# A change to a kernel

A Trainium2 kernel in raw Bass. Each change is traced through the code before it is run; then its result is given, and at the end why.

## The inputs

From the reference program:

~~~python
kernel_name = 'mk_hybrid_d1_jaxref_r8_52dbc0'
~~~

The reference program's inputs, by name, type and shape:

~~~text
L0_attn_a_x: float32 [4, 1024, 128]
L0_attn_a_Wq: float32 [128, 128]
L0_attn_a_Wk: float32 [128, 128]
L0_attn_a_Wv: float32 [128, 128]
L0_attn_a_Wo: float32 [128, 128]
L0_attn_b_ln_g: float32 [128]
L0_attn_b_ln_b: float32 [128]
L0_attn_b_W_in: float32 [128, 512]
L0_attn_b_conv_w: float32 [256, 4]
L0_attn_b_conv_b: float32 [256]
L0_attn_b_W_xp: float32 [256, 40]
L0_attn_b_W_dt: float32 [8, 256]
L0_attn_b_b_dt: float32 [256]
L0_attn_b_A_log: float32 [256, 16]
L0_attn_b_D_param: float32 [256]
L0_attn_b_W_out: float32 [256, 128]
L0_attn_b_res_scale: float32 [1]
L0_ffn_k0: bool [256, 512]
L0_ffn_k1: bool [512, 512]
L0_ffn_k2: bool [512, 128]
L0_ffn_s0: float32 []
L0_ffn_s1: float32 []
L0_ffn_s2: float32 []
~~~

## The kernel

This version passes the check below. Parts that the changes do not touch are left out, as marked.

~~~python
from contextlib import ExitStack
import numpy as np
import concourse.bass as bass
from concourse import mybir
F32 = mybir.dt.float32
BF16 = mybir.dt.bfloat16
F16 = mybir.dt.float16
U8 = mybir.dt.uint8
ALU = mybir.AluOpType
ACT = mybir.ActivationFunctionType
AX = mybir.AxisListType
NB, T, C, NH, HD = 4, 1024, 128, 16, 8
E2, NS, KC, RK = 2, 16, 4, 8
EPS = 1e-5
NEG = -1e30
# ... lines 16 to 22 stand in the diff
def constants():
    out = np.zeros((128, NCONST + 3 * 512), np.float32)
    def put(name, a):
        at, n = CONST[name]
        out[: a.shape[0], at:at + n] = a.reshape(a.shape[0], n)
    p = np.arange(128)
    put("ident", np.eye(128, dtype=np.float32))
    q, k = np.arange(32)[:, None], np.arange(64)[None, :]
    win = np.where((k <= q + 32) & (k >= q + 1), 0.0, NEG)
    first = np.where((k <= q + 32) & (k >= q + 1) & (k >= 32), 0.0, NEG)
    r, c = np.arange(32)[:, None], np.arange(32)[None, :]
    stride = np.where((r // 16 == c // 16) & (c % 16 < r % 16), 0.0, NEG)
    head = np.concatenate([first, win] * 4, 1)
    rest = np.concatenate([win] * 8, 1)
# ... lines 37 to 46 stand in the diff
UNITS = [(kind, g, kk) for kind, g in GROUPS for kk in range(2 if kind else 4)]
# ... lines 48 to 55 stand in the diff
NCORE = NM * NR
def channels(r):
    return r // 16, r % 4, r % 16 // 4
# ... lines 59 to 71 stand in the diff
        att(-3.6, "aln_s", b)
        att(-2.8, "aqk_t", b)
        att(-2.7, "aap_p", b)
        att(-2.4, "aqk_s", b)
        for g in range(2):
# ... lines 77 to 102 stand in the diff
        ffn(0.0, "fln_v")
        ffn(1.0, "fln_p")
        ffn(2.0, "fln_t")
# ... lines 106 to 118 left out
    for m in range(NM):
# ... lines 120 to 134 left out
        for eb in range(2):
            at = 7.4 + 3.8 * eb
# ... lines 137 to 156 left out
        for eb in range(2):
            at = 32 * m + 16 * eb
# ... lines 159 to 163 left out
def hybrid_block(nc, ins, out):
    ctx = ExitStack()
    with ctx:
        def sb(name, shape, dt=F32):
            return ctx.enter_context(nc.sbuf_tensor(name, shape, dt))
        def sem(name):
            return ctx.enter_context(nc.semaphore(name))
        banks = [ctx.enter_context(nc.psum_tensor(f"ps{i}", [128, 512], F32)) for i in range(8)]
        dtd = [nc.dram_tensor(f"dtd{i}", (256, 512), F32, kind="Internal").ap() for i in range(2)]
        bcd = [nc.dram_tensor(f"bcd{i}", (32, 512), F32, kind="Internal").ap() for i in range(2)]
        cst = sb("cst", [128, NCONST])
# ... lines 175 to 181 stand in the diff
        X = sb("X", [128, NB * 8, C])
        WT = sb("WT", [128, 4, 128])
# ... lines 184 to 200 left out
        ND = 10
        D = sb("d", [128, ND, 512])
        mraw0 = D[:, 0:2, :].rearrange("p a n -> p (a n)")
        mraw1 = D[:, 2:4, :].rearrange("p a n -> p (a n)")
        cwr = D[:, 4:6, :].rearrange("p a n -> p (a n)")
        kraw = D[:, 6:8, :].rearrange("p a n -> p (a n)").bitcast(U8)
        k0r = kraw[:, 0:1024].rearrange("p (a n) -> p a n", a=2)
        k1r = kraw[:, 1024:3072].rearrange("p (a n) -> p a n", a=4)
        k2r = kraw[:, 3072:3584].rearrange("p (a n) -> p a n", a=4)
# ... lines 210 to 215 stand in the diff
        aP = LNA[:, :, :].rearrange("p a n -> p (a n)")
        LNF = sb("lnf", [128, 4, C])
        LNM = sb("lnm", [128, 4, C])
        aT = sb("aT", [128, 32 + T])
# ... lines 220 to 238 stand in the diff
        xnT = sb("xnT", [128, 4 + 512])
        none = sb("none", [128, 4])
# ... lines 241 to 249 left out
        l_x = [sem(f"l_x{b}") for b in range(NB)]
        l_cst, l_m0, l_m1, l_s, l_wu, l_win, l_cw = (sem(n) for n in ("l_cst", "l_m0", "l_m1", "l_s", "l_wu", "l_win", "l_cw"))
        l_w = sem("l_w")
        l_k0, l_k1, l_k2 = (sem(n) for n in ("l_k0", "l_k1", "l_k2"))
# ... lines 254 to 266 stand in the diff
        t_mz, s_mz, t_mu, s_mu, s_silu = (sem(n) for n in ("t_mz", "s_mz", "t_mu", "s_mu", "s_silu"))
        t_mx, s_mx, t_md, s_md, v_md, p_md, s_sp, v_sp = (sem(n) for n in ("t_mx", "s_mx", "t_md", "s_md", "v_md", "p_md", "s_sp", "v_sp"))
        t_bb, s_da, v_dr, v_sc, p_hl, p_cm, t_y, v_yg, p_gt, t_mo, v_mo = (
            sem(n) for n in ("t_bb", "s_da", "v_dr", "v_sc", "p_hl", "p_cm", "t_y", "v_yg", "p_gt", "t_mo", "v_mo"))
        V_MASK, V_SEL, V_FFN, V_WK, V_AN, V_ONES, V_END = 2, 7, 17, 18, 19, 31, 33
        emptied = {}
        class Ring:
            def __init__(self, which):
                self.which, self.n = which, 0
            def turn(self, eng, *by):
                k = self.which[self.n % len(self.which)]
                self.n += 1
                for s, v in emptied.get(k, ()):
                    eng.wait_ge(s, v)
                emptied[k] = by
                return banks[k]
        bank_of = {}
# ... lines 284 to 288 left out
        def _(eng):
# ... lines 290 to 343 left out
            def dt8_d(u):
# ... lines 345 to 347 left out
                if u == 0:
                    eng.wait_ge(v_set, V_END)
                    eng.wait_ge(t_al, 1)
# ... lines 351 to 353 left out
                eng.dma_start(D[:, u % ND, :], dtd[m % 2][e:e + 8, :].unsqueeze(1).to_broadcast((8, 16, 512))).then_inc(l_d[u % ND], 16)
            def store_d(b):
                eng.wait_ge(v_fx, FFN_AT[b, 2, 1] + 1)
                eng.dma_start(out[b].rearrange("(i p) c -> p i c", p=128), X[:, 8 * b:8 * b + 8, :]).then_inc(l_out, 16)
            mine = {"mx_d": mx_d, "dt_d": dt_d, "split_d": split_d, "dt8_d": dt8_d, "store_d": store_d}
            for name, at in plan:
                if name in mine:
                    mine[name](*at)
            eng.wait_ge(l_out, 16 * NB)
        @block.tensor
        def _(eng):
            def turn(*by):
# ... lines 366 to 375 stand in the diff
            def aln_t(b):
                for h in range(2):
                    bank = bank_of["aln", b, h] = turn((s_aat, 2 * b + h + 1))
# ... lines 379 to 382 left out
            def aqk_t(b):
                if b == 0:
                    eng.wait_ge(s_wt, 1)
                eng.wait_ge(s_aat, 2 * b + 2)
                for h in range(2):
                    for i in range(2):
                        n = 4 * b + 2 * h + i
                        bank = bank_of["aqk", b, h, i] = turn((s_aqk, n + 1))
                        eng.matmul(bank[:, :], WT[:, i, :], aT[:, 32 + 512 * h:544 + 512 * h], start=True, stop=True).then_inc(t_aqk, 1)
            def aval_t(b, gi):
                kind, g = GROUPS[gi]
# ... lines 394 to 406 left out
            def asc_t(b, u):
                kind, g, kk = UNITS[u]
                U, gi = NU * b + u, group_of(u)
                nw = 4 if kind else 2
# ... lines 411 to 430 left out
            def atr_t(b, u):
                U = NU * b + u
                bank = bank_of["tr", b, u] = turn((s_pt, U + 1))
                eng.wait_ge(s_exp, U + 1)
                sx = Sx[U % 2]
                for k in range(4):
                    t = eng.transpose(bank[:, 128 * k:128 * k + 128], sx[:, 128 * k:128 * k + 128], ident)
                t.then_inc(t_at, 1)
            def apv_t(b, u):
                kind, g, kk = UNITS[u]
                U, gi = NU * b + u, group_of(u)
                nw = 4 if kind else 2
                ng = 8 // nw
                V, pt = (V1, V2)[kind][g % 2], PT[U % 2]
                if U == 0:
                    eng.wait_ge(v_set, V_ONES)
                eng.wait_ge(s_av, 8 * b + gi + 1)
# ... lines 448 to 483 stand in the diff
                bank = bank_of["fln", i] = turn((v_ffa, i + 1))
                eng.wait_ge(p_fno, i + 1)
                for k in range(4):
                    t = eng.transpose(bank[:, 128 * k:128 * k + 128], LNF[:, k, :], ident)
                t.then_inc(t_ftr, 1)
            def fl1_t(f, mo):
                i = FFN_AT[f]
                if i == 0 and mo == 0:
                    eng.wait_ge(v_set, V_FFN)
# ... lines 493 to 498 left out
            def fl2_t(f, mo):
# ... lines 500 to 508 left out
            def fl3_t(f):
# ... lines 510 to 576 left out
            def mout_t(m):
# ... lines 578 to 580 left out
                bank = bank_of["mo", m] = turn((v_mo, m + 1))
                eng.wait_ge(p_gt, 2 * m + 2)
                for k in range(4):
                    for eb in range(2):
# ... lines 585 to 592 stand in the diff
                if name in mine:
                    mine[name](*at)
        @block.vector
        def _(eng):
            mk_ = masks[:, :, :].rearrange("p a n -> p (a n)")
            eng.wait_ge(l_m0, 16)
            eng.tensor_copy(mk_[:, 0:1024], mraw0).then_inc(v_set, 1)
            eng.wait_ge(l_m1, 16)
            eng.tensor_copy(mk_[:, 1024:1536], mraw1[:, 0:512]).then_inc(v_set, 1)
            eng.wait_ge(l_cst, 16)
            for k in range(4):
                eng.tensor_copy(e4[:, 32 * k:32 * k + 32], ident[:, 0:32]).then_inc(v_set, 1)
            eng.tensor_copy(dsel[:, :, :].rearrange("p a (i n) -> p (a i) n", n=NS), e32[0:96, :].unsqueeze(2).to_broadcast((96, 32, NS))).then_inc(v_set, 1)
            eng.wait_ge(l_s, 48)
            eng.tensor_scalar(sgn[:, 0:3], s3, 0.0, None, ALU.is_gt).then_inc(v_set, 1)
            eng.tensor_scalar(sgn[:, 3:6], s3, 0.0, None, ALU.is_lt).then_inc(v_set, 1)
# ... lines 609 to 611 left out
            eng.tensor_tensor(fsc[:, 0:3], sgn[:, 0:3], s3, ALU.mult).then_inc(v_set, 1)
            eng.tensor_scalar(sgn[:, 3:4], sgn[:, 0:1], 2.0, None, ALU.mult).then_inc(v_set, 1)
            eng.tensor_scalar(sgn[:, 4:5], sgn[:, 1:2], 0.125, None, ALU.mult).then_inc(v_set, 1)
            eng.wait_ge(l_k0, 16)
            eng.tensor_tensor(kt, k0r[:, 0, :], k0r[:, 1, :], ALU.subtract).then_inc(v_set, 1)
            eng.wait_ge(v_set, 14)
            eng.tensor_scalar(w0[:, :], kt, sgn[:, 3:4], None, ALU.mult).then_inc(v_set, 1)
            eng.wait_ge(l_k1, 16)
            eng.tensor_scalar(w1[:, :, :].rearrange("p a n -> p (a n)"), kraw[:, 1024:3072],
                              0.5, sgn[:, 4:5], ALU.subtract, ALU.mult).then_inc(v_set, 1)
            eng.wait_ge(l_k2, 16)
            eng.tensor_scalar(w2[:, :, :].rearrange("p a n -> p (a n)"), kraw[:, 3072:3584],
                              2.0, 1.0, ALU.mult, ALU.subtract).then_inc(v_set, 1)
            cwv = cwr.rearrange("p (e k) -> p k e", k=KC)
            eng.wait_ge(l_wu, 16)
            eng.wait_ge(l_cw, 16)
# ... lines 628 to 638 stand in the diff
            def stats(name, src, n, st_sem, ag_sem, done):
                st, mv, _ = LN[name]
# ... lines 641 to 645 left out
            def aln_v(b):
                eng.wait_ge(l_x[b], 16)
                if b:
                    eng.wait_ge(p_ars, 4 * b - 1)
                    eng.wait_ge(v_aag, 8 * b)
# ... lines 651 to 714 stand in the diff
                eng.wait_ge(t_jo, J + 1)
                eng.wait_ge(p_ano, 2 * b + 2)
                eng.tensor_tensor(xv, bank_of["jo", b, g][:, 0:256], xv, ALU.add).then_inc(v_jx, 1)
            def fln_v(f):
                (b, which, h), i = f, FFN_AT[f]
                if which == 1:
                    eng.wait_ge(v_jx, 4 * b + 2 * h + 2)
# ... lines 722 to 777 left out
            def scan_v(u):
# ... lines 779 to 784 left out
                eng.tensor_tensor_scan(d, d, bank_of["gb", u][:, :], hl[:, r:r + 1] if m % 2 else 0.0, ALU.mult, ALU.add).then_inc(v_sc, 1)
            def yev_v(m, eb):
# ... lines 787 to 790 left out
                eng.scalar_tensor_tensor(yg[:, eb, :], yg[:, eb, :], Dp[:, eb:eb + 1], bank_of["y", m, eb][:, :],
                                         ALU.mult, ALU.add).then_inc(v_yg, 1)
            def mout_v(m):
                b, h = m // 2, m % 2
                xv = X[:, 8 * b + 4 * h:8 * b + 4 * h + 4, :].rearrange("p a c -> p (a c)")
# ... lines 796 to 802 stand in the diff
                if name in mine:
                    mine[name](*at)
        @block.scalar
        def _(eng):
            eng.preload_act_table_set(TABLES)
            eng.wait_ge(t_wt, 1)
            eng.copy(WT[:, :, :].rearrange("p a n -> p (a n)"), bank_of["wt"][:, :]).then_inc(s_wt, 1)
            eng.wait_ge(t_al, 1)
            eng.activation(An[:, :], bank_of["al"][:, 0:32], ACT.Exp).then_inc(s_ap, 1)
            def aln_s(b):
                for h in range(2):
                    if b == h == 0:
                        eng.wait_ge(p_set, 2)
# ... lines 816 to 820 left out
            def aqk_s(b):
                if b == 0:
                    eng.wait_ge(p_set, 3)
                else:
                    eng.wait_ge(p_aqm, 8 * b)
                    eng.wait_ge(t_sc, NU * b)
                for h in range(2):
                    n = 4 * b + 2 * h
                    eng.wait_ge(t_aqk, n + 1)
                    eng.copy(QT[:, 512 * h:512 * h + 512], bank_of["aqk", b, h, 0][:, :]).then_inc(s_aqk, 1)
                    eng.wait_ge(t_aqk, n + 2)
                    for a in range(4):
                        t = eng.copy(KD[32 * a:32 * a + 32, a, 32 + 512 * h:544 + 512 * h], bank_of["aqk", b, h, 1][32 * a:32 * a + 32, :])
                    t.then_inc(s_aqk, 1)
            def aval_s(b, gi):
                kind, g = GROUPS[gi]
# ... lines 837 to 850 stand in the diff
                sx = Sx[U % 2]
                eng.wait_ge(v_sub, U + 1)
                eng.activation(sx[:, :], sx[:, :], ACT.Exp).then_inc(s_exp, 1)
            def atr_s(b, u):
                U = NU * b + u
                if U >= 2:
# ... lines 857 to 888 stand in the diff
                    eng.wait_ge(t_f3, i)
                eng.wait_ge(t_ftr, i + 1)
                eng.copy(fa[:, 0, :], bank_of["fln", i][:, :]).then_inc(s_ffa, 1)
# ... lines 892 to 949 left out
            def split1_s(m, eb):
                n = 2 * m + eb
                eng.wait_ge(p_md, 4 * n + 4)
                eng.copy(hi, sE[:, :]).then_inc(s_sp, 1)
            def split3_s(m, eb):
                n = 2 * m + eb
                eng.wait_ge(v_sp, 2 * n + 1)
                eng.copy(mid, sE[:, :]).then_inc(s_sp, 1)
            def decay_s(u):
                d = D[:, u % ND, :]
                eb, q, w = channels(u % NR)
                g = 16 * eb + 4 * q + w
                if u == 0:
# ... lines 963 to 969 stand in the diff
                if name in mine:
                    mine[name](*at)
        @block.gpsimd
        def _(eng):
            eng.memset(expo[:, :], -0.5).then_inc(p_set, 1)
            eng.memset(aT[:, 0:32], 0.0).then_inc(p_set, 1)
            eng.memset(KD[:, :, :], 0.0).then_inc(p_set, 1)
# ... lines 977 to 983 stand in the diff
                eng.wait_ge(rs_sem, done + 1)
# ... lines 985 to 988 left out
                eng.tensor_scalar(rs[:, 1, 0:n], rs[:, 1, 0:n], -1.0, 0.0, ALU.mult, ALU.add).then_inc(rs_sem, 1)
# ... lines 990 to 993 left out
            def aln_p(b):
# ... lines 995 to 1003 left out
            def aap_p(b):
                eng.wait_ge(s_aat, 2 * b + 2)
                for g in range(2):
                    eng.tensor_scalar(aP[:, 512 * g:512 * g + 512].rearrange("p (r j) -> p r j", j=16),
                                      aT[:, 32:32 + T].rearrange("p (j r) -> p r j", r=64)[:, 32 * g:32 * g + 32, :],
                                      1.0, 0.0, ALU.mult, ALU.add).then_inc(p_aap, 1)
            def aqm_p(b, gi):
                kind, g = GROUPS[gi]
                qm = QM[gi % 2]
                eng.wait_ge(s_aqk, 4 * b + 4)
                if 8 * b + gi >= 2:
                    bb, gg = (b, gi - 2) if gi >= 2 else (b - 1, gi + 6)
                    eng.wait_ge(t_sc, NU * bb + (2 * gg + 2 if gg < 4 else 8 + 4 * (gg - 4) + 4))
                Qs = QT[:, :].rearrange("p (j r) -> p r j", r=64)
                for j in range(4):
                    if kind:
                        src = Qs[:, 16 * g:16 * g + 16, :].rearrange("p (a r) j -> p a r j", r=2)
                        dst = qm[:, :, j, :].rearrange("p a (r j) -> p a r j", r=2)
                    else:
                        src = QT[:, 256 * g:256 * g + 256].rearrange("p (a n) -> p a n", n=32)
# ... lines 1024 to 1048 stand in the diff
                    eng.wait_ge(t_ftr, i)
                    eng.wait_ge(p_fno, i)
# ... lines 1051 to 1055 left out
            def mln_p(m):
                _, mv, _ = LN["m"]
# ... lines 1058 to 1090 left out
            def dt_p(m, eb):
# ... lines 1092 to 1098 left out
                eng.tensor_tensor(sR[:, :], sR[:, :], sL[:, :], ALU.add).then_inc(p_md, 1)
# ... lines 1100 to 1102 left out
            def out_p(u):
# ... lines 1104 to 1108 left out
                if m % 2 == 0:
                    eng.tensor_scalar(hl[:, r:r + 1], d[:, 511:512], 1.0, 0.0, ALU.mult, ALU.add).then_inc(p_hl, 1)
                    eng.wait_ge(p_hl, NR * (m // 2) + r + 1)
                eng.tensor_tensor(d, d, CR[m % 2][:, :], ALU.mult).then_inc(p_cm, 1)
            def gate_p(m, eb):
# ... lines 1114 to 1120 stand in the diff
                    mine[name](*at)
_INS = {"x": "L0_attn_a_x", "Wq": "L0_attn_a_Wq", "Wk": "L0_attn_a_Wk", "Wv": "L0_attn_a_Wv", "Wo": "L0_attn_a_Wo",
# ... lines 1123 to 1126 left out
def kernel(**inputs):
# ... lines 1128 to 1132 left out
    arrays, args = {}, {}
    for short, name in _INS.items():
# ... lines 1135 to 1138 left out
        args[short] = nc.dram_tensor(f"in_{short}", a.shape, _mybir.dt.from_np(a.dtype), kind="ExternalInput").ap()
    c = constants()
    arrays["in_consts"] = c
    args["consts"] = nc.dram_tensor("in_consts", c.shape, _mybir.dt.from_np(c.dtype), kind="ExternalInput").ap()
# ... lines 1143 to 1146 left out
~~~

## The check

Each version is built for the chip and then run in the instruction-level simulator with its race detector on. The run must end, and the outputs must be finite and agree with the reference within bounds. A version can fail by a data race, a semaphore race, a deadlock, NaN or inf, wrong values, a read of memory that it has not written, or a refusal by the build. The simulator fills memory that was never written with NaN and refuses most reads of bytes that still belong to an earlier tile.

## Change 1, to the kernel above

~~~diff
--- before.py
+++ after.py
@@ -16,7 +16,7 @@
 TABLES = "natural_log_exp_and_others"
 CONST = {}
 _at = 0
-for _name, _n in (("ident", 128), ("e32", 32), ("hmask", 4), ("dmask", 32), ("qmask", 4), ("hsel", 128), ("csel", 56)):
+for _name, _n in (("ident", 128), ("e32", 32), ("qmask", 4), ("csel", 56)):
     CONST[_name] = (_at, _n)
     _at += _n
 NCONST = _at
@@ -37,10 +37,7 @@
     far = np.concatenate([stride] * 16, 1)
     out[:, NCONST:] = np.tile(np.concatenate([head, rest, far], 1), (4, 1))
     put("e32", (p[:, None] % 32 == np.arange(32)[None, :]).astype(np.float32))
-    put("hmask", (p[:, None] // 32 == np.arange(4)[None, :]).astype(np.float32))
-    put("dmask", (p[:, None] // 32 == np.arange(32)[None, :] // 8).astype(np.float32))
     put("qmask", ((p[:, None] // 8 % 4 == np.arange(4)[None, :]) * float(HD) ** -0.5).astype(np.float32))
-    put("hsel", (np.arange(16)[:, None] == p[None, :] // 8).astype(np.float32))
     put("csel", (np.arange(56)[None, :] == 24 + p[:, None] // 16).astype(np.float32))
     return out
 GROUPS = [(1, g) for g in range(4)] + [(0, g) for g in range(4)]
@@ -48,8 +45,6 @@
 NU = len(UNITS)
 def group_of(u):
     return u // 2 if u < 8 else 4 + (u - 8) // 4
-def half_of(u):
-    return u if u < 8 else 8 + (u - 8) // 2
 def pv_count(b, u):
     return 24 * b + (2 * (u + 1) if u < 8 else 16 + (u - 7)) + 8 * b
 NM, NR = 2 * NB, 32
@@ -59,13 +54,14 @@
 FFN_FROM = {(b, p, h): 64 * b + (16 * h - 40 if p == 1 else (16 * h + 56 if b < NB - 1 or h else 40))
             for b in range(NB) for p in (1, 2) for h in range(2)}
 FFN_AT = {f: i for i, f in enumerate(sorted(FFN_FROM, key=FFN_FROM.get))}
+GAP = 2.5
 def timetable():
     rows = []
     def put(at, name, *args):
         rows.append((at, len(rows), name, args))
     for b in range(NB):
         def att(tick, name, *args):
-            put(64 * b - 84 + 1.7 * tick, name, *args)
+            put(64 * b - 84 + 1.6 * tick, name, *args)
         att(-6.0, "aln_v", b)
         att(-5.2, "aln_p", b)
         att(-4.0, "aln_t", b)
@@ -77,26 +73,29 @@
             att(-1.4 + 0.1 * g, "aqm_p", b, g)
             att(-1.0 + 0.1 * g, "aval_t", b, g)
             att(-0.7 + 0.1 * g, "aval_s", b, g)
-        for u in range(NU):
-            g = group_of(u)
-            att(u, "asc_t", b, u)
-            att(u + 0.45, "asc_v", b, u)
-            att(u + 0.85, "asc_s", b, u)
-            att(u + 1.3, "atr_t", b, u)
-            att(u + 1.65, "atr_s", b, u)
-            att(u + 2.2, "apv_t", b, u)
-            att(u + 2.6, "apv_v", b, u)
-            if (u == 0 or group_of(u - 1) != g) and 1 <= g < 7:
+        for v in range(NU):
+            u = v + (GAP if v >= 8 else 0)
+            g = group_of(v)
+            att(u, "asc_t", b, v)
+            att(u + 0.45, "asc_v", b, v)
+            att(u + 0.85, "asc_s", b, v)
+            att(u + 1.3, "atr_t", b, v)
+            att(u + 1.65, "atr_s", b, v)
+            att(u + 2.2, "apv_t", b, v)
+            att(u + 2.6, "aown_s", b, v)
+            if v < 8:
+                att(u + 3.0, "afar_v", b, v)
+            if (v == 0 or group_of(v - 1) != g) and 1 <= g < 7:
                 att(u + 0.1, "aqm_p", b, g + 1)
-            if (u == NU - 1 or group_of(u + 1) != g) and g + 2 < 8:
+            if (v == NU - 1 or group_of(v + 1) != g) and g + 2 < 8:
                 att(u + 2.3, "aval_t", b, g + 2)
                 att(u + 2.7, "aval_s", b, g + 2)
-            if u == NU - 1 or half_of(u + 1) != half_of(u):
-                att(u + 3.3, "aout_t", b, half_of(u))
-                att(u + 3.7, "aout_s", b, half_of(u))
         for g in range(4):
-            for k, name in enumerate(("jmax_v", "jsub_p", "jexp_s", "jsum_p", "jrec_v", "jwt_p", "jsel_t", "jmix_v", "jout_t", "jx_v")):
-                att(8 + 4 * g + 3 + 4.2 + 0.45 * k, name, b, g)
+            last = GAP + 8 + 4 * g + 3
+            att(last - 3 + 0.4, "aback_v", b, g)
+            for tick, name in ((0.6, "jsub_p"), (0.95, "jexp_s"), (2.9, "jsum_p"), (3.2, "jrec_v"), (3.5, "jmix_p"), (4.1, "jtr_v"),
+                               (4.4, "jout_t"), (4.8, "jx_v")):
+                att(last + tick, name, b, g)
     for f, base in FFN_FROM.items():
         def ffn(tick, name, *args):
             put(base + 0.95 * tick, name, f, *args)
@@ -175,7 +174,7 @@
         def const(name, rows=128):
             at, n = CONST[name]
             return cst[0:rows, at:at + n]
-        ident, hmask, dmask, e32, qmask, csel = (const(n) for n in ("ident", "hmask", "dmask", "e32", "qmask", "csel"))
+        ident, e32, qmask, csel = (const(n) for n in ("ident", "e32", "qmask", "csel"))
         masks = sb("masks", [128, 3, 512], BF16)
         e4 = sb("e4", [128, 128], BF16)
         dsel = sb("dsel", [96, 4, 128], BF16)
@@ -210,6 +209,7 @@
         Wraw = D[:, 8, :].rearrange("p (a n) -> p a n", a=4)
         kt = D[:, 9, :]
         Al = D[0:32, 7, 384:512]
+        Wor = D[:, 3, 256:384]
         LN = {n: (sb(f"{n}st", [128, 8, 6]), sb(f"{n}mv", [128, 8, 2]), sb(f"{n}rs", [128, 2, 8])) for n in "afm"}
         mr = sb("mr", [128, 4, 4])
         LNA = sb("lna", [128, 8, C])
@@ -220,19 +220,18 @@
         KD = sb("KD", [128, 4, 32 + T])
         QT = sb("QT", [128, T])
         QM = [sb(f"qm{i}", [128, 8, 4, 32]) for i in range(2)]
-        V1 = [sb(f"v1{i}", [128, 4, 2, 4, 33]) for i in range(2)]
-        V2 = [sb(f"v2{i}", [128, 2, 4, 4, 33]) for i in range(2)]
+        V1 = [sb(f"v1{i}", [128, 4, 2, 16, 9]) for i in range(2)]
+        V2 = [sb(f"v2{i}", [128, 2, 4, 16, 9]) for i in range(2)]
         Sx = [sb(f"sx{i}", [128, 512]) for i in range(2)]
         PT = [sb(f"pt{i}", [128, 4, 128]) for i in range(2)]
-        mx = [sb(f"mx{i}", [128, 16]) for i in range(4)]
-        OM = [sb(f"om{i}", [128, 4, 4, 32]) for i in range(2)]
-        LS = [sb(f"ls{i}", [128, 4, 4, 4]) for i in range(2)]
-        LM = [sb(f"lm{i}", [128, 4, 4, 4]) for i in range(4)]
-        far = sb("far", [128, T])
-        farc = sb("farc", [16, 2, T])
-        near = [sb(f"near{i}", [128, 256]) for i in range(2)]
-        nearc = sb("nearc", [16, 2, 256])
-        tmc = sb("tmc", [16, 4, 256])
+        ZF = [sb(f"zf{i}", [128, 4, 4, 16]) for i in range(2)]
+        ZN = [sb(f"zn{i}", [128, 8, 4, 9]) for i in range(2)]
+        MN = [sb(f"mn{i}", [128, 8, 4]) for i in range(2)]
+        FC = sb("fc", [128, 2, T])
+        FR = [sb(f"fr{i}", [128, 2, 8, 2, 16]) for i in range(2)]
+        JW = [sb(f"jw{i}", [128, 3, 32]) for i in range(2)]
+        JO = [sb(f"jo{i}", [128, 8, 4, 8]) for i in range(2)]
+        JT = [sb(f"jt{i}", [128, 256]) for i in range(2)]
         H0 = sb("h0", [128, 2, 4, 512], F16)
         H1 = sb("h1", [128, 2, 4, 512], F16)
         fa = H1[:, 0, 0:2, :]
@@ -254,13 +253,13 @@
         l_wx, l_wdt, l_wo, l_al, l_v, l_out = (sem(n) for n in ("l_wx", "l_wdt", "l_wo", "l_al", "l_v", "l_out"))
         l_bc, l_br, l_dt, l_du = (sem(n) for n in ("l_bc", "l_br", "l_dt", "l_du"))
         l_d = [sem(f"l_d{i}") for i in range(ND)]
-        t_wt, t_al, s_wt, v_set, p_set, s_ap = (sem(n) for n in ("t_wt", "t_al", "s_wt", "v_set", "p_set", "s_ap"))
+        t_wt, t_al, s_wt, v_set, p_set, p_wo, s_ap = (sem(n) for n in ("t_wt", "t_al", "s_wt", "v_set", "p_set", "p_wo", "s_ap"))
         v_ast, v_aag, p_ars, p_ano, t_atr, s_aat, p_aap = (sem(n) for n in ("v_ast", "v_aag", "p_ars", "p_ano", "t_atr", "s_aat", "p_aap"))
         t_aqk, s_aqk, t_av, s_av, p_aqm = (sem(n) for n in ("t_aqk", "s_aqk", "t_av", "s_av", "p_aqm"))
-        t_sc, v_mx, v_sub, v_pk, s_exp, t_at, s_pt, t_pv, v_lm = (sem(n) for n in ("t_sc", "v_mx", "v_sub", "v_pk", "s_exp", "t_at", "s_pt", "t_pv", "v_lm"))
-        t_ao, s_ao = sem("t_ao"), sem("s_ao")
-        v_ja, p_jb, s_jc, p_jf, v_jr, p_jw, t_jb, v_jh, v_jm, t_jo, v_jx = (
-            sem(n) for n in ("v_ja", "p_jb", "s_jc", "p_jf", "v_jr", "p_jw", "t_jb", "v_jh", "v_jm", "t_jo", "v_jx"))
+        t_sc, v_mx, v_mn, v_sub, s_exp, t_at, s_pt, t_pv, s_own, v_far, v_back = (
+            sem(n) for n in ("t_sc", "v_mx", "v_mn", "v_sub", "s_exp", "t_at", "s_pt", "t_pv", "s_own", "v_far", "v_back"))
+        p_jb, s_jc, p_jf, v_jr, p_jw, v_jt, t_jo, v_jx = (
+            sem(n) for n in ("p_jb", "s_jc", "p_jf", "v_jr", "p_jw", "v_jt", "t_jo", "v_jx"))
         v_fst, v_fag, p_frs, p_fno, t_ftr, s_ffa, v_ffa = (sem(n) for n in ("v_fst", "v_fag", "p_frs", "p_fno", "t_ftr", "s_ffa", "v_ffa"))
         t_f1, s_f1, v_f1, t_f2, s_f2, v_f2, t_f3, v_fx = (sem(n) for n in ("t_f1", "s_f1", "v_f1", "t_f2", "s_f2", "v_f2", "t_f3", "v_fx"))
         v_mst, v_mag, p_mrs, p_mno, p_mxa, t_mtr, s_mxn = (sem(n) for n in ("v_mst", "v_mag", "p_mrs", "p_mno", "p_mxa", "t_mtr", "s_mxn"))
@@ -366,10 +365,11 @@
                 return rings["work"].turn(eng, *by)
             bank = bank_of["wt"] = turn((s_wt, 1))
             eng.wait_ge(l_w, 64)
+            eng.wait_ge(p_wo, 1)
             eng.wait_ge(l_cst, 16)
-            for j in range(4):
-                t = eng.transpose(bank[:, 128 * j:128 * j + 128], Wraw[:, j, :], ident)
-            t.then_inc(t_wt, 1)
+            for j in range(3):
+                eng.transpose(bank[:, 128 * j:128 * j + 128], Wraw[:, j, :], ident)
+            eng.transpose(bank[:, 384:512], Wor, ident).then_inc(t_wt, 1)
             bank = bank_of["al"] = turn((s_ap, 1))
             eng.wait_ge(l_al, 16)
             eng.transpose(bank[:, 0:32], Al, ident[0:32, 0:32]).then_inc(t_al, 1)
@@ -448,36 +448,18 @@
                 eng.wait_ge(s_pt, U + 1)
                 for o in range(4 // ng):
                     n = pv_count(b, u) - 4 // ng + o
-                    bank = bank_of["pv", b, u, o] = turn((v_lm, n + 1))
-                    bo = bank[:, 0:264].rearrange("p (w a n) -> p w a n", w=nw, a=ng)
+                    bank = bank_of["pv", b, u, o] = turn((s_own, n + 1))
+                    bo = bank[:, 0:288].rearrange("p (w a n) -> p w a n", w=nw, a=ng)
                     for k in range(ng):
                         a = ng * o + k
-                        t = eng.matmul(bo[:, :, k, :], pt[:, a, :], V[:, kk, :, a, :], start=True, stop=True)
+                        t = eng.matmul(bo[:, :, k, :], pt[:, a, :], V[:, kk, :, 4 * a:4 * a + 4, :].rearrange("p w j n -> p w (j n)"), start=True, stop=True)
                     t.then_inc(t_pv, 1)
-            def aout_t(b, hf):
-                H = 16 * b + hf
-                last = hf if hf < 8 else 8 + 2 * (hf - 8) + 1
-                om, lm = OM[H % 2], (LS[H % 2], LM[H % 4])
-                bank = bank_of["ao", b, hf] = turn((s_ao, H + 1))
-                eng.wait_ge(v_lm, pv_count(b, last))
-                for k in range(4):
-                    eng.matmul(bank[:, 32 * k:32 * k + 32], om[:, k, :, :].rearrange("p a n -> p (a n)"), e32, start=True, stop=True)
-                for x in range(2):
-                    for k in range(4):
-                        t = eng.matmul(bank[0:16, 128 + 128 * x + 32 * k:160 + 128 * x + 32 * k],
-                                       lm[x][:, k, :, :].rearrange("p a b -> p (a b)"), e32, start=True, stop=True)
-                t.then_inc(t_ao, 1)
-            def jsel_t(b, g):
-                J = 4 * b + g
-                bank = bank_of["jb", b, g] = turn((v_jh, 2 * J + 2))
-                eng.wait_ge(p_jw, 2 * J + 2)
-                eng.matmul(bank[:, :], const("hsel", 16), tmc[:, 0:2, :], start=True, stop=True).then_inc(t_jb, 1)
             def jout_t(b, g):
                 J = 4 * b + g
                 bank = bank_of["jo", b, g] = turn((v_jx, J + 1))
-                eng.wait_ge(v_jm, J + 1)
+                eng.wait_ge(v_jt, J + 1)
                 for k in range(2):
-                    t = eng.matmul(bank[:, 128 * k:128 * k + 128], near[g % 2][:, 128 * k:128 * k + 128], WT[:, 3, :], start=True, stop=True)
+                    t = eng.matmul(bank[:, 128 * k:128 * k + 128], JT[g % 2][:, 128 * k:128 * k + 128], WT[:, 3, :], start=True, stop=True)
                 t.then_inc(t_jo, 1)
             def fln_t(f):
                 i = FFN_AT[f]
@@ -585,8 +567,8 @@
                         t = eng.matmul(bank[:, 128 * k:128 * k + 128], yg[:, eb, 128 * k:128 * k + 128], Wout[:, eb, :],
                                        start=(eb == 0), stop=(eb == 1))
                 t.then_inc(t_mo, 1)
-            mine = {"aln_t": aln_t, "aqk_t": aqk_t, "aval_t": aval_t, "asc_t": asc_t, "atr_t": atr_t, "apv_t": apv_t, "aout_t": aout_t,
-                    "jsel_t": jsel_t, "jout_t": jout_t, "fln_t": fln_t, "fl1_t": fl1_t, "fl2_t": fl2_t, "fl3_t": fl3_t,
+            mine = {"aln_t": aln_t, "aqk_t": aqk_t, "aval_t": aval_t, "asc_t": asc_t, "atr_t": atr_t, "apv_t": apv_t,
+                    "jout_t": jout_t, "fln_t": fln_t, "fl1_t": fl1_t, "fl2_t": fl2_t, "fl3_t": fl3_t,
                     "mln_t": mln_t, "mz_t": mz_t, "mu_t": mu_t, "mx_t": mx_t, "dt_t": dt_t, "cast_t": cast_t, "csum_t": csum_t,
                     "mout_t": mout_t}
             for name, at in plan:
@@ -628,11 +610,11 @@
             eng.tensor_tensor(Wk[:, :, :], cwv, mraw1[:, 512:768].unsqueeze(1).to_broadcast((128, KC, 256)), ALU.mult).then_inc(v_set, 1)
             eng.wait_ge(s_ap, 1)
             eng.tensor_scalar(An[:, :], An[:, :], -1.0, None, ALU.mult).then_inc(v_set, 1)
-            eng.wait_ge(p_set, 8)
+            eng.wait_ge(p_set, 10)
             for v, n in ((V1[0], 2), (V1[1], 2), (V2[0], 4), (V2[1], 4)):
                 r = 128 // n
                 for k in range(n):
-                    eng.memset(v[r * k:r * k + r, :, k, :, 32], 1.0).then_inc(v_set, 1)
+                    eng.memset(v[r * k:r * k + r, :, k, :, 8], 1.0).then_inc(v_set, 1)
             eng.tensor_tensor(fsc[:, 3:4], fsc[:, 0:1], fsc[:, 1:2], ALU.mult).then_inc(v_set, 1)
             eng.wait_ge(v_set, 32)
             eng.tensor_scalar(fsc[:, 3:4], fsc[:, 3:4], s3[:, 2:3], 64.0, ALU.mult, ALU.mult).then_inc(v_set, 1)
@@ -651,64 +633,59 @@
                 stats("a", lambda j: X[:, 8 * b + j, :], 8, v_ast, v_aag, 8 * b)
             def asc_v(b, u):
                 kind, g, kk = UNITS[u]
-                U, H = NU * b + u, 16 * b + half_of(u)
+                U = NU * b + u
                 kw, nw = (32, 4) if kind else (64, 2)
                 na = 4 * nw
-                bank, mm, sx, lm = bank_of["sc", b, u], mx[U % 4], Sx[U % 2], LM[H % 4]
-                sv = bank[:, :].rearrange("p (a k) -> p a k", k=kw)
-                if U >= 4:
-                    eng.wait_ge(v_pk, U - 3)
+                bank, sx = bank_of["sc", b, u], Sx[U % 2]
+                sv = bank[:, :].rearrange("p (a w k) -> p a w k", a=4, w=nw)
+                if kind:
+                    mm = ZF[U % 2][:, :, :, 9].rearrange("p w a -> p a w")
+                    if 8 * b + u >= 2:
+                        eng.wait_ge(v_far, 8 * b + u - 1)
+                else:
+                    mm = MN[g % 2][:, 2 * kk:2 * kk + 2, :].rearrange("p w a -> p a w")
+                    if kk == 0 and 4 * b + g >= 2:
+                        eng.wait_ge(p_jb, 4 * b + g - 1)
                 eng.wait_ge(t_sc, U + 1)
-                eng.tensor_reduce(mm[:, 0:na], sv, AX.X, ALU.max).then_inc(v_mx, 1)
+                eng.tensor_reduce(mm, sv, AX.X, ALU.max).then_inc(v_mx, 1)
+                eng.wait_ge(v_mx, U + 1)
+                if kind == 0:
+                    if kk == 0:
+                        eng.wait_ge(v_back, 2 * (4 * b + g) + 2)
+                    fm = FR[g % 2][:, :, 2 * kk:2 * kk + 2, :, 9].rearrange("p c w a -> p c a w")
+                    mc = mm.rearrange("p (c a) w -> p c a w", c=2)
+                    eng.tensor_tensor(mc, mc, fm, ALU.max).then_inc(v_mn, 1)
+                    eng.wait_ge(v_mn, 16 * b + u - 7)
                 if U >= 2:
                     eng.wait_ge(t_at, U - 1)
-                eng.wait_ge(v_mx, U + 1)
-                eng.tensor_tensor(sx[:, :].rearrange("p (a k) -> p a k", k=kw), sv, mm[:, 0:na].unsqueeze(2).to_broadcast((128, na, kw)),
+                eng.tensor_tensor(sx[:, :].rearrange("p (a w k) -> p a w k", a=4, w=nw), sv, mm.unsqueeze(3).to_broadcast((128, 4, nw, kw)),
                                   ALU.subtract).then_inc(v_sub, 1)
-                if H >= 4:
-                    eng.wait_ge(t_ao, H - 3)
-                at = 0 if kind else nw * (kk % 2)
-                eng.tensor_tensor(lm[:, at:at + nw, :, :],
-                                  mm[:, 0:na].rearrange("p (a w) -> p w a", w=nw).unsqueeze(3).to_broadcast((128, nw, 4, 4)),
-                                  hmask.unsqueeze(1).unsqueeze(1).to_broadcast((128, nw, 4, 4)), ALU.mult).then_inc(v_pk, 1)
-            def apv_v(b, u):
-                kind, g, kk = UNITS[u]
-                H = 16 * b + half_of(u)
-                nw = 4 if kind else 2
-                ng = 8 // nw
-                om, lm = OM[H % 2], LS[H % 2]
-                at = 0 if kind else nw * (kk % 2)
-                ws = slice(at, at + nw)
-                if H >= 2:
-                    eng.wait_ge(t_ao, H - 1)
-                for o in range(4 // ng):
-                    n = pv_count(b, u) - 4 // ng + o
-                    bo = bank_of["pv", b, u, o][:, 0:264].rearrange("p (w a n) -> p w a n", w=nw, a=ng)
-                    gs = slice(ng * o, ng * o + ng)
-                    eng.wait_ge(t_pv, n + 1)
-                    eng.tensor_tensor(om[:, ws, gs, :], bo[:, :, :, 0:32], dmask.unsqueeze(1).unsqueeze(1).to_broadcast((128, nw, ng, 32)), ALU.mult)
-                    eng.tensor_tensor(lm[:, ws, gs, :], bo[:, :, :, 32:33].to_broadcast((128, nw, ng, 4)),
-                                      hmask.unsqueeze(1).unsqueeze(1).to_broadcast((128, nw, ng, 4)), ALU.mult).then_inc(v_lm, 1)
-            def jmax_v(b, g):
+            def afar_v(b, u):
+                _, g, kk = UNITS[u]
+                N, m = 8 * b + u, 8 * g + 4 * kk
+                if b and u == 0:
+                    eng.wait_ge(v_back, 8 * b)
+                eng.wait_ge(s_own, pv_count(b, u))
+                eng.transpose(FC[:, :, 32 * m:32 * m + 128].rearrange("p c (w q) -> p w c q", w=4),
+                              ZF[N % 2][:, :, :, :].rearrange("p w (c a) n -> p w c (a n)", c=2)).then_inc(v_far, 1)
+            def aback_v(b, g):
                 J = 4 * b + g
-                cols = slice(256 * g, 256 * g + 256)
-                eng.wait_ge(s_ao, 2 * (8 * b + 4 + g) + 2)
-                if J:
-                    eng.wait_ge(t_jb, J)
-                eng.tensor_tensor(tmc[:, 2, :], nearc[:, 1, :], farc[:, 1, cols], ALU.max).then_inc(v_ja, 1)
+                if J >= 2:
+                    eng.wait_ge(p_jw, 3 * (J - 1))
+                eng.wait_ge(v_far, 8 * b + 8)
+                far = FC[:, :, :].rearrange("p c (o q j) -> p c j o q", o=2, j=16)
+                for c in range(2):
+                    eng.transpose(FR[g % 2][:, c, :, :, :].rearrange("p (j o) a n -> p j o (a n)", o=2), far[:, c, 4 * g:4 * g + 4, :, :]).then_inc(v_back, 1)
             def jrec_v(b, g):
                 J = 4 * b + g
-                eng.wait_ge(p_jf, 3 * J + 3)
-                eng.reciprocal(tmc[:, 2, :], tmc[:, 2, :]).then_inc(v_jr, 1)
-            def jmix_v(b, g):
+                eng.wait_ge(p_jf, 2 * J + 2)
+                eng.reciprocal(JW[g % 2][:, 1, :], JW[g % 2][:, 1, :]).then_inc(v_jr, 1)
+            def jtr_v(b, g):
                 J = 4 * b + g
-                cols = slice(256 * g, 256 * g + 256)
-                bank = bank_of["jb", b, g]
-                eng.wait_ge(t_jb, J + 1)
-                eng.tensor_tensor(near[g % 2][:, :], bank[:, 0:256], near[g % 2][:, :], ALU.mult).then_inc(v_jh, 1)
-                eng.tensor_tensor(far[:, cols], bank[:, 256:512], far[:, cols], ALU.mult).then_inc(v_jh, 1)
-                eng.wait_ge(v_jh, 2 * J + 2)
-                eng.tensor_tensor(near[g % 2][:, :], near[g % 2][:, :], far[:, cols], ALU.add).then_inc(v_jm, 1)
+                if J >= 2:
+                    eng.wait_ge(t_jo, J - 1)
+                eng.wait_ge(p_jw, 4 * J + 4)
+                eng.transpose(JT[g % 2][:, :], JO[g % 2][:, :, :, :].rearrange("p w a d -> p (w a d)")).then_inc(v_jt, 1)
             def jx_v(b, g):
                 J = 4 * b + g
                 xv = X[:, 8 * b + 2 * g:8 * b + 2 * g + 2, :].rearrange("p a c -> p (a c)")
@@ -796,7 +773,7 @@
                 eng.wait_ge(t_mo, m + 1)
                 eng.wait_ge(p_mxa, m + 1)
                 eng.scalar_tensor_tensor(xv, bank_of["mo", m][:, :], res, xv, ALU.mult, ALU.add).then_inc(v_mo, 1)
-            mine = {"aln_v": aln_v, "asc_v": asc_v, "apv_v": apv_v, "jmax_v": jmax_v, "jrec_v": jrec_v, "jmix_v": jmix_v, "jx_v": jx_v,
+            mine = {"aln_v": aln_v, "asc_v": asc_v, "afar_v": afar_v, "aback_v": aback_v, "jrec_v": jrec_v, "jtr_v": jtr_v, "jx_v": jx_v,
                     "fln_v": fln_v, "flo_v": flo_v, "fl1_v": fl1_v, "fl2_v": fl2_v, "fl3_v": fl3_v, "mln_v": mln_v, "dt_v": dt_v,
                     "split2_v": split2_v, "split4_v": split4_v, "drive_v": drive_v, "scan_v": scan_v, "yev_v": yev_v, "mout_v": mout_v}
             for name, at in plan:
@@ -837,14 +814,14 @@
                 V, bank = (V1, V2)[kind][g % 2], bank_of["av", b, gi]
                 nk, r = (2, 32) if kind else (4, 64)
                 if b == 0 and gi == 0:
-                    eng.wait_ge(p_set, 8)
+                    eng.wait_ge(p_set, 10)
                 if g < 2 and b:
                     eng.wait_ge(t_pv, pv_count(b - 1, 7 if kind else 23) - (0 if g else 4))
                 elif g >= 2:
                     eng.wait_ge(t_pv, pv_count(b, 2 * (g - 2) + 1 if kind else 8 + 4 * (g - 2) + 3))
                 eng.wait_ge(t_av, 8 * b + gi + 1)
                 for s in range(128 // r):
-                    t = eng.copy(V[r * s:r * s + r, :, s, :, 0:32], bank[r * s:r * s + r, 0:128 * nk].rearrange("p (k a d) -> p k a d", k=nk, a=4))
+                    t = eng.copy(V[r * s:r * s + r, :, s, :, 0:8], bank[r * s:r * s + r, 0:128 * nk].rearrange("p (k a d) -> p k a d", k=nk, a=16))
                 t.then_inc(s_av, 1)
             def asc_s(b, u):
                 U = NU * b + u
@@ -857,32 +834,30 @@
                     eng.wait_ge(t_pv, pv_count((U - 2) // NU, (U - 2) % NU))
                 eng.wait_ge(t_at, U + 1)
                 eng.copy(PT[U % 2][:, :, :].rearrange("p a n -> p (a n)"), bank_of["tr", b, u][:, :]).then_inc(s_pt, 1)
-            def aout_s(b, hf):
-                H = 16 * b + hf
-                bank = bank_of["ao", b, hf]
-                kind, g, u = (1, hf // 2, hf % 2) if hf < 8 else (0, (hf - 8) // 2, hf % 2)
-                if kind == 0:
-                    J = 4 * b + g
-                    if J >= 2:
-                        eng.wait_ge(t_jo, J - 1)
-                    eng.wait_ge(t_ao, H + 1)
-                    eng.copy(near[g % 2][:, 128 * u:128 * u + 128], bank[:, 0:128])
-                    if J:
-                        eng.wait_ge(p_jf, 3 * J)
-                    eng.copy(nearc[:, :, 128 * u:128 * u + 128], bank[0:16, 128:384].rearrange("p (a n) -> p a n", a=2)).then_inc(s_ao, 1)
+            def aown_s(b, u):
+                kind, g, kk = UNITS[u]
+                nw = 4 if kind else 2
+                ng = 8 // nw
+                if kind:
+                    z = ZF[u % 2]
+                    if 8 * b + u >= 2:
+                        eng.wait_ge(v_far, 8 * b + u - 1)
                 else:
-                    if b:
-                        eng.wait_ge(v_jm, 4 * b)
-                        eng.wait_ge(p_jf, 12 * b)
-                    at = 2 * (8 * g + 4 * u)
-                    eng.wait_ge(t_ao, H + 1)
-                    eng.copy(far[:, :].rearrange("p (j r) -> p r j", r=64)[:, at:at + 8, :], bank[:, 0:128].rearrange("p (r j) -> p r j", j=16))
-                    eng.copy(farc[:, :, :].rearrange("p a (j r) -> p a r j", r=64)[:, :, at:at + 8, :],
-                             bank[0:16, 128:384].rearrange("p (a r j) -> p a r j", a=2, j=16)).then_inc(s_ao, 1)
+                    z = ZN[g % 2][:, 2 * kk:2 * kk + 2, :, :]
+                    if kk == 0 and 4 * b + g >= 2:
+                        eng.wait_ge(p_jw, 4 * (4 * b + g - 1))
+                for o in range(4 // ng):
+                    n = pv_count(b, u) - 4 // ng + o
+                    bo = bank_of["pv", b, u, o][:, 0:288].rearrange("p (w a n) -> p w a n", w=nw, a=ng)
+                    eng.wait_ge(t_pv, n + 1)
+                    for j in range(4):
+                        rows = slice(32 * j, 32 * j + 32)
+                        t = eng.copy(z[rows, :, ng * o:ng * o + ng, 0:9], bo[rows, :, :, 9 * j:9 * j + 9])
+                    t.then_inc(s_own, 1)
             def jexp_s(b, g):
                 J = 4 * b + g
-                eng.wait_ge(p_jb, 2 * J + 2)
-                eng.activation(tmc[:, 0:2, :], tmc[:, 0:2, :], ACT.Exp).then_inc(s_jc, 1)
+                eng.wait_ge(p_jb, J + 1)
+                eng.activation(JW[g % 2][:, 0, :], JW[g % 2][:, 0, :], ACT.Exp).then_inc(s_jc, 1)
             def fln_s(f):
                 i = FFN_AT[f]
                 if i:
@@ -963,7 +938,7 @@
                     eng.wait_ge(v_set, V_AN)
                 eng.wait_ge(l_d[u % ND], 16 * (u // ND + 1))
                 eng.activation(d, d, ACT.Exp, scale=An[:, g:g + 1]).then_inc(s_da, 1)
-            mine = {"aln_s": aln_s, "aqk_s": aqk_s, "aval_s": aval_s, "asc_s": asc_s, "atr_s": atr_s, "aout_s": aout_s, "jexp_s": jexp_s,
+            mine = {"aln_s": aln_s, "aqk_s": aqk_s, "aval_s": aval_s, "asc_s": asc_s, "atr_s": atr_s, "aown_s": aown_s, "jexp_s": jexp_s,
                     "fln_s": fln_s, "fl1_s": fl1_s, "fl2_s": fl2_s, "mln_s": mln_s, "mz_s": mz_s, "mu_s": mu_s, "silu_s": silu_s,
                     "mx_s": mx_s, "dt_s": dt_s, "split1_s": split1_s, "split3_s": split3_s, "decay_s": decay_s}
             for name, at in plan:
@@ -977,7 +952,14 @@
             eng.memset(none[:, :], 0.0).then_inc(p_set, 1)
             for v in (V1[0], V1[1], V2[0], V2[1]):
                 eng.memset(v[:, :, :, :, :], 0.0).then_inc(p_set, 1)
-            eng.wait_ge(p_set, 8)
+            for z in ZF:
+                eng.memset(z[:, :, :, :], 0.0).then_inc(p_set, 1)
+            eng.wait_ge(l_w, 64)
+            for j in range(4):
+                t = eng.tensor_scalar(Wor[:, 32 * j:32 * j + 32].rearrange("p (a d) -> p a d", a=4),
+                                      Wraw[:, 3, :].rearrange("p (a j d) -> p j a d", a=4, j=4)[:, j, :, :], 1.0, 0.0, ALU.mult, ALU.add)
+            t.then_inc(p_wo, 1)
+            eng.wait_ge(p_set, 10)
             def scales(name, n, rs_sem, done):
                 _, mv, rs = LN[name]
                 eng.tensor_scalar(rs[:, 1, 0:n], mv[:, 0:n, 1], 1.0, EPS, ALU.mult, ALU.add).then_inc(rs_sem, 1)
@@ -1024,25 +1006,45 @@
                         dst = qm[:, :, j, :]
                     t = eng.tensor_scalar(dst, src, qmask[:, j:j + 1], 0.0, ALU.mult, ALU.add)
                 t.then_inc(p_aqm, 1)
+            def parts(g):
+                fr = FR[g % 2]
+                zn = ZN[g % 2][:, :, :, :].rearrange("p w (c a) n -> p c w a n", c=2)
+                mn = MN[g % 2][:, :, :].rearrange("p w (c a) -> p c w a", c=2)
+                jw = [JW[g % 2][:, i, :].rearrange("p (c w a) -> p c w a", c=2, w=8) for i in range(3)]
+                jo = JO[g % 2][:, :, :, :].rearrange("p w (c a) d -> p c w a d", c=2)
+                return fr, zn, mn, jw, jo
             def jsub_p(b, g):
                 J = 4 * b + g
-                cols = slice(256 * g, 256 * g + 256)
-                eng.wait_ge(v_ja, J + 1)
-                eng.tensor_tensor(tmc[:, 0, :], nearc[:, 1, :], tmc[:, 2, :], ALU.subtract).then_inc(p_jb, 1)
-                eng.tensor_tensor(tmc[:, 1, :], farc[:, 1, cols], tmc[:, 2, :], ALU.subtract).then_inc(p_jb, 1)
+                fr, _, mn, jw, _ = parts(g)
+                if J >= 2:
+                    eng.wait_ge(p_jw, 4 * (J - 1))
+                eng.wait_ge(v_mn, 4 * J + 4)
+                eng.wait_ge(v_back, 2 * J + 2)
+                eng.tensor_tensor(jw[0], fr[:, :, :, :, 9], mn, ALU.subtract).then_inc(p_jb, 1)
             def jsum_p(b, g):
                 J = 4 * b + g
-                cols = slice(256 * g, 256 * g + 256)
+                fr, zn, _, jw, _ = parts(g)
                 eng.wait_ge(s_jc, J + 1)
-                eng.tensor_tensor(tmc[:, 2, :], nearc[:, 0, :], tmc[:, 0, :], ALU.mult).then_inc(p_jf, 1)
-                eng.tensor_tensor(tmc[:, 3, :], farc[:, 0, cols], tmc[:, 1, :], ALU.mult).then_inc(p_jf, 1)
-                eng.wait_ge(p_jf, 3 * J + 2)
-                eng.tensor_tensor(tmc[:, 2, :], tmc[:, 2, :], tmc[:, 3, :], ALU.add).then_inc(p_jf, 1)
-            def jwt_p(b, g):
+                eng.wait_ge(s_own, pv_count(b, 8 + 4 * g + 3))
+                eng.tensor_tensor(jw[1], fr[:, :, :, :, 8], jw[0], ALU.mult).then_inc(p_jf, 1)
+                eng.wait_ge(p_jf, 2 * J + 1)
+                eng.tensor_tensor(jw[1], jw[1], zn[:, :, :, :, 8], ALU.add).then_inc(p_jf, 1)
+            def jmix_p(b, g):
                 J = 4 * b + g
+                fr, zn, _, jw, jo = parts(g)
                 eng.wait_ge(v_jr, J + 1)
-                eng.tensor_tensor(tmc[:, 0, :], tmc[:, 0, :], tmc[:, 2, :], ALU.mult).then_inc(p_jw, 1)
-                eng.tensor_tensor(tmc[:, 1, :], tmc[:, 1, :], tmc[:, 2, :], ALU.mult).then_inc(p_jw, 1)
+                eng.tensor_tensor(jw[2], jw[0], jw[1], ALU.mult).then_inc(p_jw, 1)
+                if J >= 2:
+                    eng.wait_ge(v_jt, J - 1)
+                for c in range(2):
+                    eng.tensor_tensor(zn[:, c, :, :, 0:8], zn[:, c, :, :, 0:8], jw[1][:, c, :, :].unsqueeze(3).to_broadcast((128, 8, 2, 8)), ALU.mult)
+                eng.wait_ge(p_jw, 4 * J + 1)
+                for c in range(2):
+                    eng.tensor_tensor(fr[:, c, :, :, 0:8], fr[:, c, :, :, 0:8], jw[2][:, c, :, :].unsqueeze(3).to_broadcast((128, 8, 2, 8)), ALU.mult).then_inc(p_jw, 1)
+                eng.wait_ge(p_jw, 4 * J + 3)
+                for c in range(2):
+                    t = eng.tensor_tensor(jo[:, c, :, :, :], zn[:, c, :, :, 0:8], fr[:, c, :, :, 0:8], ALU.add)
+                t.then_inc(p_jw, 1)
             def fln_p(f):
                 (b, which, h), i = f, FFN_AT[f]
                 if i:
@@ -1114,7 +1116,7 @@
                 yg = u2[m % 2]
                 eng.wait_ge(v_yg, 2 * m + eb + 1)
                 eng.tensor_tensor(yg[:, eb, :], yg[:, eb, :], zs[m % 2][:, eb, :], ALU.mult).then_inc(p_gt, 1)
-            mine = {"aln_p": aln_p, "aap_p": aap_p, "aqm_p": aqm_p, "jsub_p": jsub_p, "jsum_p": jsum_p, "jwt_p": jwt_p, "fln_p": fln_p,
+            mine = {"aln_p": aln_p, "aap_p": aap_p, "aqm_p": aqm_p, "jsub_p": jsub_p, "jsum_p": jsum_p, "jmix_p": jmix_p, "fln_p": fln_p,
                     "mln_p": mln_p, "dt_p": dt_p, "out_p": out_p, "gate_p": gate_p}
             for name, at in plan:
                 if name in mine:
~~~

### Trace

1. The hunks in order.
 - Constants: `hmask`, `dmask`, `hsel` leave `CONST`; `half_of` goes.
 - Timetable: `GAP = 2.5`, tick scale 1.7 to 1.6. The names `apv_v`, `aout_*`, `jmax_v`, `jwt_p`, `jsel_t`, `jmix_v` give way to `aown_s`, `afar_v`, `aback_v`, `jmix_p`, `jtr_v`.
 - Buffers: `Wor` in `D[:, 3, 256:384]`; `V1`/`V2` get 16x9 in place of 4x33; `ZF`, `ZN`, `MN`, `FC`, `FR`, `JW`, `JO`, `JT` replace `mx` to `tmc`.
 - Semaphores: `p_wo`, `v_mn`, `s_own`, `v_far`, `v_back`, `v_jt` are new; several leave.
 - Tensor: the fourth weight transpose reads `Wor`; `apv_t` writes 288 columns; `jout_t` reads `JT`.
 - Vector: `p_set` wait of 10; `asc_v` rewritten; `afar_v`, `aback_v`, `jtr_v` added.
 - Scalar: `aval_s` layout, `aown_s`, `jexp_s` on `JW`.
 - GpSimd: two `ZF` memsets, the `Wor` copy, `jsub_p`, `jsum_p`, `jmix_p`.

2. Setup. Do the 10 increments of `p_set` exist? `expo`, `aT`, `KD`, `none` are four, the V tiles four, `for z in ZF` two: 10. `Wor` is written after `l_w >= 64` and read after `eng.wait_ge(p_wo, 1)`. It equals `mraw1[:, 768:896]`; the printed reads of `mraw1` end at column 768. The load of `mraw1` is left out, so its width is not checked here.

3. Space. Per partition, the removed tiles from `mx` to `tmc` take 256+4096+512+1024+4096+8192+2048+2048+4096 = 26368 bytes. The new ones take 2048+2304+256+8192+4096+768+2048+2048 = 21760, and V grows by 1536. The total falls.

4. `apv_t` shapes. For kind 1, `nw=4`, `ng=2`: 4*2*36 = 288. For kind 0, `nw=2`, `ng=4`: 288 again. The moving operand is `[128, nw, 36]`, and `bo[:, :, k, :]` matches. 288 fp32 is 1152 bytes, inside one bank. `aown_s` takes `9*j:9*j+9` on the 32 rows of `j`, which is the diagonal block. It evacuates on ScalarE, which may read PSUM. This holds.

5. `afar_v` shapes. The input is `[128, 4, 2, 32]` from `ZF`; the output is the same shape in `FC` columns `32*m` to `32*m+128`. The greatest `m` is 8*3+4 = 28, ending at 1024 = T. The 32x32 block form is what the Trainium skill gives for a VectorE transpose. In `aback_v`, `FR[:, c]` becomes `[4, 2, 32]`, equal to the sliced `far`. This holds.

6. `aback_v` waits `p_jw >= 3*(J-1)`, although `jmix_p` gives four increments per J. For J=3 it waits for 6, while the read of `FR` in J=1 ends at 8. Is `FR` overwritten too early? On the same vector queue `jtr_v(J-2)` waits for `p_jw >= 4*(J-2)+4`, that is 8 for J=3. Its tick is `last+4.1` = 17.6+4(g-2) = 9.6+4g, and `aback_v` sits at 10.9+4g. With the queue in tick order the stronger wait comes first, so the short count does no harm.

7. Is `aback_v` ahead of its reader? `asc_v` of the first kind-0 unit of g sits at 8+4g+2.5+0.45 = 10.95+4g, after 10.9+4g. It waits `v_back >= 2*J+2`, and two transposes per J supply that. `aback_v` needs `v_far >= 8*b+8`; `afar_v` of unit 7 is at 10.0. This closes.

8. The `ZF` ring has two tiles, `U % 2`. Kind-1 units run u = 0 to 7. `asc_v` writes the maximum into column 9 after:
 `if 8 * b + u >= 2: eng.wait_ge(v_far, 8 * b + u - 1)`.
 The only increment of `v_far` is the transpose in `afar_v`, which is also on VectorE. So the program order on that queue decides whether the wait can be met.
 - u=0, tick 0.45: no wait.
 - u=1, tick 1.45: no wait.
 - u=2, tick 2.45: waits `v_far >= 1`, which `afar_v(0, 0)` gives.
 - `afar_v` is put by `att(u + 3.0, "afar_v", b, v)`, so unit 0 has tick 3.0.
 Thus `asc_v(0, 2)` precedes `afar_v(0, 0)` in tick order, and the vector queue waits on an instruction behind it. The Trainium skill's VectorE queue is strict FIFO, so nothing overtakes.

9. Could another entry or rule move `afar_v` forward? `GAP` is added only for `v >= 8`, and both ticks use the same scale of 1.6, which keeps 2.45 < 3.0. `put` stores `(at, len(rows), name, args)`, and each engine runs `for name, at in plan`, calling whatever is in `mine`. The line that turns rows into `plan` is left out; the stored key and the sorting of `FFN_AT` point to order by `at`. If rows stayed in insertion order, unit 0's `afar_v` would come before unit 2's `asc_v`. But then each engine would run whole attention batches before anything else, and the ticks would be pointless. Tick order is the reading the printed lines support.

10. Does it recur? In general `asc_v(v+2)` has tick v+2.45 and `afar_v(v)` v+3.0, so each v from 0 to 5 has the inversion. For a middle trip, u=5 at tick 5.45 waits `v_far >= 4`, supplied by unit 3 at tick 6.0. For b=1, u=0 waits `v_far >= 7`, long since put. The first trip already stops the queue.

11. What else stands at that moment? Scalar's `aown_s(0, 0)` at 2.6 can run, since `t_pv` needs only the units already exponentiated, and it raises `s_own`. That feeds `afar_v`, which is not reached. Scalar then stops at `asc_s(2)` on `v_sub >= 3`; tensor stops at `atr_t(2)` on `s_exp`. No other engine increments `v_far`, so the wait is never met.

12. Remaining places, briefly. `jmix_p` has no increment on the `zn` multiplies, but the later wait `p_jw >= 4*J+3` is met by instructions issued after them. Each GpSimd core works on its own 16 partitions, so no other core's bytes are read. `jsub_p`, `jsum_p` and `jexp_s` counts agree: 1, 2 and 1 per J. `aown_s` for kind 0 waits `p_jw >= 4*(J-1)`, given by `jmix_p(J-2)` at 9+4g, before 13.1+4g.

13. Weighing. The unmet wait in `asc_v(0, 2)` is independent of timing and comes at the third attention unit, before the combination code runs. No build fault or earlier unordered access appears in the printed lines. The short `p_jw` wait is covered by `jtr_v`. The forecast is a hang of the vector queue, with the unseen construction of `plan` as the main uncertainty.

Verdict before the run: it deadlocks (chance of passing: 10 in 100).

### Result

The version deadlocked.

~~~text
DeadlockException: Deadlock detected!
simulate(): machine quiescent with 18 timeline(s) still parked — deadlock:
  core 0 I-12275: parked on SemWait { wait: SyncWait { sync_type: semaphore, id: 154, ant_name: Some("t_sc"), wait_mode: sem_ge_imm, wait_value: Some(6), wait_reg: None }, receive_overhead_ns: 35 }
  core 0 I-1281: parked on SemWait { wait: SyncWait { sync_type: semaphore, id: 157, ant_name: Some("v_sub"), wait_mode: sem_ge_imm, wait_value: Some(3), wait_reg: None }, receive_overhead_ns: 12 }
  core 0 I-6233: parked on SemWait { wait: SyncWait { sync_type: semaphore, id: 163, ant_name: Some("v_far"), wait_mode: sem_ge_imm, wait_value: Some(1), wait_reg: None }, receive_overhead_ns: 11 }
  core 0 I-83: parked on SemWait { wait: SyncWait { sync_type: semaphore, id: 201, ant_name: Some("s_mx"), wait_mode: sem_ge_imm, wait_value: Some(1), wait_reg: None }, receive_overhead_ns: 0 }
  core 0 I-9592: parked on SemWait { wait: SyncWait { sync_type: semaphore, id: 157, ant_name: Some("v_sub"), wait_mode: sem_ge_imm, wait_value: Some(3), wait_reg: None }, receive_overhead_ns: 8 }
[cut]
~~~

## Why change 1 failed

Another version passed the same check. Against the failing version (the hunks that bear on the fault; 3 others are left out):

~~~diff
--- before.py
+++ after.py
@@ -224,7 +224,7 @@
         V2 = [sb(f"v2{i}", [128, 2, 4, 16, 9]) for i in range(2)]
         Sx = [sb(f"sx{i}", [128, 512]) for i in range(2)]
         PT = [sb(f"pt{i}", [128, 4, 128]) for i in range(2)]
-        ZF = [sb(f"zf{i}", [128, 4, 4, 16]) for i in range(2)]
+        ZF = [sb(f"zf{i}", [128, 4, 4, 16]) for i in range(4)]
         ZN = [sb(f"zn{i}", [128, 8, 4, 9]) for i in range(2)]
         MN = [sb(f"mn{i}", [128, 8, 4]) for i in range(2)]
         FC = sb("fc", [128, 2, T])
@@ -639,9 +639,9 @@
                 bank, sx = bank_of["sc", b, u], Sx[U % 2]
                 sv = bank[:, :].rearrange("p (a w k) -> p a w k", a=4, w=nw)
                 if kind:
-                    mm = ZF[U % 2][:, :, :, 9].rearrange("p w a -> p a w")
-                    if 8 * b + u >= 2:
-                        eng.wait_ge(v_far, 8 * b + u - 1)
+                    mm = ZF[u % 4][:, :, :, 9].rearrange("p w a -> p a w")
+                    if 8 * b + u >= 4:
+                        eng.wait_ge(v_far, 8 * b + u - 3)
                 else:
                     mm = MN[g % 2][:, 2 * kk:2 * kk + 2, :].rearrange("p w a -> p a w")
                     if kk == 0 and 4 * b + g >= 2:
@@ -662,16 +662,16 @@
                                   ALU.subtract).then_inc(v_sub, 1)
             def afar_v(b, u):
                 _, g, kk = UNITS[u]
-                N, m = 8 * b + u, 8 * g + 4 * kk
+                m = 8 * g + 4 * kk
                 if b and u == 0:
                     eng.wait_ge(v_back, 8 * b)
                 eng.wait_ge(s_own, pv_count(b, u))
                 eng.transpose(FC[:, :, 32 * m:32 * m + 128].rearrange("p c (w q) -> p w c q", w=4),
-                              ZF[N % 2][:, :, :, :].rearrange("p w (c a) n -> p w c (a n)", c=2)).then_inc(v_far, 1)
+                              ZF[u % 4][:, :, :, :].rearrange("p w (c a) n -> p w c (a n)", c=2)).then_inc(v_far, 1)
             def aback_v(b, g):
                 J = 4 * b + g
                 if J >= 2:
-                    eng.wait_ge(p_jw, 3 * (J - 1))
+                    eng.wait_ge(p_jw, 4 * (J - 1))
                 eng.wait_ge(v_far, 8 * b + 8)
                 far = FC[:, :, :].rearrange("p c (o q j) -> p c j o q", o=2, j=16)
                 for c in range(2):
@@ -839,9 +839,9 @@
                 nw = 4 if kind else 2
                 ng = 8 // nw
                 if kind:
-                    z = ZF[u % 2]
-                    if 8 * b + u >= 2:
-                        eng.wait_ge(v_far, 8 * b + u - 1)
+                    z = ZF[u % 4]
+                    if 8 * b + u >= 4:
+                        eng.wait_ge(v_far, 8 * b + u - 3)
                 else:
                     z = ZN[g % 2][:, 2 * kk:2 * kk + 2, :, :]
                     if kk == 0 and 4 * b + g >= 2:
~~~

The message parks I-6233 on `v_far` >= 1. In `asc_v`, `if 8 * b + u >= 2: eng.wait_ge(v_far, 8 * b + u - 1)` asks for exactly 1 at b=0, u=2. Only the transpose in `afar_v` increments `v_far`, and it is on the vector queue too. The timetable puts `asc_v` of unit u at u+0.45 and `afar_v` at u+3.0. Unit 2's wait (2.45) therefore stands ahead of unit 0's transpose (3.0), and the queue waits on an instruction behind it. Two `ZF` tiles are too few when a tile is freed 2.55 ticks after it is first written.

The `v_sub` >= 3 waits follow, since unit 2's subtraction never issues. So does `t_sc` >= 6, the value `aqm_p` needs for gi=4.

The repair makes four `ZF` tiles, indexes them by `u % 4`, and waits `8 * b + u - 3`. Unit 4 at 4.45 now needs unit 0's transpose at 3.0, and unit u needs unit u-4's, at u-1. This cures the cycle; no check is silenced.

The deciding rule is the Trainium skill's strict FIFO for VectorE, applied to the order the code's ticks give. A chip would hang too (not run): the same wait precedes its only source on that queue.

The trace in hindsight. Step 8 decided it: it named the wait, value 1 and the inversion 2.45 before 3.0. Step 9 rested on the left-out line that builds `plan`; the park at `v_far` >= 1 settles that doubt in favour of tick order.

Step 11 is likely false in "tensor stops at `atr_t(2)` on `s_exp`". Two instructions are parked on `v_sub` >= 3. One fits `asc_s`; the other is likely the tensor queue, held by a bank turn; the `asc_t` lines that would name `v_sub` as a bank's release are left out. The cut list names no engines.

The short `p_jw` count of step 6 was judged harmless: at J=3 it asks 6, while `jtr_v` already demands 8. The passing version nevertheless has `4 * (J - 1)`, so the short count is gone there.

To carry over. When a buffer ring's release moves to an instruction on the same in-order queue as its next writer, compare their places in the issue order: the ring must be deep enough that each release is queued before the wait that needs it.
